# A change to a kernel

A Trainium2 kernel in raw Bass. Each change is traced through the code before it is run; then its result is given, and at the end why.

## The inputs

From the reference program:

~~~python
kernel_name = 'mk_gnn_preln_d1_gnn_r8_a946c1'
~~~

The reference program's inputs, by name, type and shape:

~~~text
x: float32 [12500, 256]
src: int32 [212500]
dst: int32 [212500]
L0_gnn_g0: float32 [256]
L0_gnn_b0: float32 [256]
L0_gnn_W1a: float32 [256, 256]
L0_gnn_b1a: float32 [256]
L0_gnn_g1: float32 [256]
L0_gnn_bt1: float32 [256]
L0_gnn_W1b: float32 [256, 256]
L0_gnn_b1b: float32 [256]
L0_gnn_W2a: float32 [256, 256]
L0_gnn_b2a: float32 [256]
L0_gnn_g2: float32 [256]
L0_gnn_bt2: float32 [256]
L0_gnn_W2b: float32 [256, 256]
L0_gnn_b2b: float32 [256]
~~~

## The kernel

This version passes the check below. Parts that the changes do not touch are left out, as marked.

~~~python
import math
from contextlib import ExitStack
from itertools import islice
import concourse.bass as bass
from concourse import mybir
P = 128
N = 12500
D = 256
E = 212500
KC = D // P
LN_EPS = 1e-5
BN_EPS = 1e-5
NB = (N + P - 1) // P
NPAD = NB * P
LAST = N - (NB - 1) * P
CH = 7
NCH = NB // CH
LB = NCH // 2
NPAIR = NB // 2
PB = 4
DP = 260
PITCH = NB + 2
NPOS = P * PITCH
STRIDES = (4, 5)
TABLE = (1 + len(STRIDES)) * NPOS + 8
LR = 1932
NR = (E + LR - 1) // LR
TAIL = E - (NR - 1) * LR
SORT = 2048
GIVEN = 16 * P
RAW = GIVEN // P
ROWS_OF = [4, 4, 3, 2, 2, 2, 1, 1, 1]
T = len(ROWS_OF)
NT = T * NR
PAIRED = {0: (2, 3), 1: (2, 3), 2: (1, 2), 4: (0, 1), 5: (0, 1), 3: (1,)}
CODED = list(PAIRED)
HOT_AT = {0: 0, 1: 2, 2: 4, 4: 6, 5: 8, 3: 10}
FIRST_AT = {0: 11, 1: 12, 2: 13, 3: 14, 6: 15, 7: 16, 8: 17}
UNITS = 18
PRODUCTS = [([(0, FIRST_AT[t])] if t in FIRST_AT else []) + [(d, HOT_AT[t] + i) for i, d in enumerate(PAIRED.get(t, ()))]
            for t in range(T)]
LAST_PAIRED = max(CODED) + 1
SINGLE = 7
PAIR = 5
SLOT_OVER = [(2 * P, -2.0 ** (32 * 6 - 127)), (3 * P, -2.0 ** (32 * 3 - 127)), (LAST_PAIRED * P, 2.0 ** (32 * 6 - 127))]
SLOT_UNDER = [(2 * P - 1, -2.0 ** (32 * 3 - 127)), (4 * P - 1, 0.0)]
UP = 512
PAD_SRC = 1000 * P + P - 1
SRC_CAP = 13500
REMOVED = float(2 ** 22)
DROPPED = float(2 ** 126)
WHOLE = 1.5 * 2 ** 23
LN_VAR_AT = (12, 47)
LN_REST_AT = (20, 50)
NODES_PER_ROW = LR * N / E
NODE_TOL = 60
LEAST = [g * NODES_PER_ROW - NODE_TOL for g in range(NR)]
BLOCK_END = [max(g for g in range(NR) if LEAST[g] < P * (b + 1)) for b in range(NB)]
BLOCKS_AFTER = [[b for b in range(NB) if BLOCK_END[b] == g] for g in range(NR)]
BLOCKS_REACHED = [min(NB, int(LEAST[g] + 2 * NODE_TOL) // P + 2) for g in range(NR)]
TWICE = 18
ONLY_PAIRS = range(LAST_PAIRED)
ONLY_SINGLES = range(LAST_PAIRED, T)
STORED_FIRST = 3
COPIES_BESIDE = 5
def tiles_of(layer, g):
    return ONLY_PAIRS if layer and g < TWICE else range(T)
TILES = ([(0, g, t) for g in range(NR) for t in range(T)]
         + [(1, g, t) for g in range(TWICE) for t in ONLY_SINGLES]
         + [(1, g, t) for g in range(NR) for t in tiles_of(1, g)])
NUMBER = {tile: k for k, tile in enumerate(TILES)}
def visit(layer, g):
    return layer * (NR + TWICE) + g
def tiles_up_to(layer, g):
    return NUMBER[layer, g, tiles_of(layer, g)[-1]] + 1
RING = 38
LANDINGS = 24
TILE_AT, TILE_BEFORE = [], []
def place_tiles():
    at, holder = 0, [None] * RING
    for k, (_, _, t) in enumerate(TILES):
        n = ROWS_OF[t]
        if at + n > RING:
            at = 0
        TILE_AT.append(at)
        TILE_BEFORE.append(max([h for h in holder[at:at + n] if h is not None] + [k - LANDINGS] * (k >= LANDINGS), default=None))
        holder[at:at + n] = [k] * n
        at += n
place_tiles()
BN_EARLY = max(b for b in range(NB) if BLOCK_END[b - 1] + 4 <= NR - 4)
LAST_PIECES = [(0, 3), (3, 5), (5, 6), (6, 7)]
AT_ONCE = 4
TAKES = NR * RAW // AT_ONCE
QUARTER = 64
# ... lines 95 to 102 left out
ALU = mybir.AluOpType
ACT = mybir.ActivationFunctionType
def build(nc, x, src, dst, g0, b0, W1a, b1a, g1, bt1, W1b, b1b, W2a, b2a, g2, bt2, W2b, b2b, out):
    tables = [nc.dram_tensor(f"node_rows_{i}", (TABLE, DP), F32, kind="Internal").ap() for i in range(2)]
    layers = [(W1a, b1a, g1, bt1, W1b, b1b), (W2a, b2a, g2, bt2, W2b, b2b)]
    ctx = ExitStack()
    with ctx:
        def sb(name, shape, dt=F32):
            return ctx.enter_context(nc.sbuf_tensor(name, shape, dt))
        def pb(name, shape):
            return ctx.enter_context(nc.psum_tensor(name, shape, F32))
        def sem(name):
            return ctx.enter_context(nc.semaphore(name))
# ... lines 116 to 142 left out
        dst_raw = sb("dst_raw", [P, NR * RAW], I16)
        sum_major = sb("sum_major", [P, 2, KC, P])
        iota_row = sb("iota_row", [P, 3 * P])
        part_col = sb("part_col", [P, 1])
# ... lines 147 to 172 left out
        w_b = [sb(f"w_b{i}", [P, KC, D]) for i in range(2)]
        vec = sb("vec", [P, 8, KC])
        bias_b = [sb(f"bias_b{i}", [P, D]) for i in range(2)]
        bn_less = sb("bn_less", [P, KC])
        bn_stats = sb("bn_stats", [P, KC, 3 + NB * 6])
        ln_sum, ln_less, ln_square, ln_var, ln_root, ln_half = [bn_stats[:, 0, i * NB:(i + 1) * NB] for i in range(6)]
        ln_scale, ln_bias = [bn_stats[:, 1, i * NB:(i + 1) * NB] for i in range(2)]
        unread = ([sum_major[:, i, :, :].rearrange("p k f -> p (k f)") for i in range(2)]
                  + [lane_all[:, i * D:(i + 1) * D] for i in range(3)] + [code_all[:, i * D:(i + 1) * D] for i in range(2)])
        bn_square, bn_weight = [bn_stats[:, 1, i * NB:(i + 1) * NB].rearrange("p (k q) -> p k q", k=KC) for i in (2, 3)]
        bn_mv = sb("bn_mv", [P, KC, 2])
        bn_rstd = sb("bn_rstd", [P, KC])
        bn_scale = sb("bn_scale", [P, KC])
        bn_shift = sb("bn_shift", [P, KC])
        bn_var = sb("bn_var", [P, KC])
        bn_root = sb("bn_root", [P, KC])
        bn_half = sb("bn_half", [P, KC])
        shift_row = sb("shift_row", [1, D])
        degree_row = sb("degree_row", [1, 2, P])
        agg_ps = [pb(f"agg_ps{i}", [P, 512]) for i in range(2)]
        tr_ps = [pb(f"tr_ps{i}", [P, 512]) for i in range(2)]
        lane_ps = pb("lane_ps", [P, 512])
        mm_ps = [pb(f"mm_ps{i}", [P, 512]) for i in range(2)]
        set_ps = pb("set_ps", [P, 512])
        pair_ps = tr_ps + mm_ps
        raw_ps = agg_ps + tr_ps + mm_ps + [set_ps, lane_ps]
        x_loaded = [sem(f"x_loaded{i}") for i in range(LB)]
        edges_loaded = sem("edges_loaded")
        consts_loaded = sem("consts_loaded")
        pool_consts = sem("pool_consts")
        pool_setup = sem("pool_setup")
        setup_done = sem("setup_done")
        setup_products = sem("setup_products")
        sort_step = sem("sort_step")
# ... lines 207 to 245 left out
        pair_measured = sem("pair_measured")
        sum_transposed = sem("sum_transposed")
        sum_taken = sem("sum_taken")
        z_done = sem("z_done")
        z_kept = sem("z_kept")
        z_measured = sem("z_measured")
        bn_step = sem("bn_step")
        bn_early = sem("bn_early")
        bn_inverted = sem("bn_inverted")
# ... lines 255 to 261 left out
        def block_of(b):
            return acc[:, bass.ds(b * DP, D)]
        def half_block(b, k):
            return acc[:, bass.ds(b * DP + k * P, P)]
        def chunk_of(c):
            return acc[:, c * (CH * DP):(c + 1) * (CH * DP)].rearrange("p (k f) -> p k f", f=DP)[:, :, 0:D]
        def dram_chunk(dram, c):
            return dram[c * (CH * P):(c + 1) * (CH * P), :].rearrange("(k p) f -> p k f", p=P)
        def short_chunk(dram, sbuf):
            first = (NCH - 1) * CH * P
            cut = first + (CH - 1) * P
            return ((dram[first:cut, :].rearrange("(k p) f -> p k f", p=P), sbuf[:, 0:CH - 1, :]),
                    (dram[cut:N, :], sbuf[0:LAST, CH - 1, :]))
        def x_slot(i):
            return rows[:, i * CH * D:(i + 1) * CH * D].rearrange("p (k f) -> p k f", f=D)
        def at(table, i):
            return table[0:1, bass.ds(i, 1)]
        def tile_rows(k, first, width):
            at_row = (TILE_AT[k] + first) * DP
            return rows[:, at_row:at_row + width]
        def landed(k):
            return 16 * (k // LANDINGS + 1)
        def last_landed(layer, i):
            return landed(max(k for k in range((layer + 1) * NT) if k % LANDINGS == i))
        def by_tile(of, tiles):
            return of[:, :].rearrange("p (g j) -> p j g", j=tiles)
        def bank_tiles(bank):
            return bank[:, :].rearrange("p (j g) -> p j g", g=P)[:, :, 0:NR]
        def places(table, b0, b1):
            return table[0:NPOS, :].rearrange("(p b) f -> p b f", b=PITCH)[:, b0:b1, :]
        def block_rows(b0, b1, step=1):
            return acc[:, :].rearrange("p (b f) -> p b f", f=DP)[:, b0:b1:step, :]
        def strided_places(table, b0, b1):
            for i, stride in enumerate(STRIDES):
                copy = table[(i + 1) * NPOS:(i + 2) * NPOS, :].rearrange("(r p j) f -> r p j f", r=stride, j=PITCH // stride)
                for r in range(stride):
                    first = b0 + (r - b0) % stride
                    n = len(range(first, b1, stride))
                    if n:
                        yield copy[r, :, first // stride:first // stride + n, :], block_rows(first, b1, stride)
        def spare_places(table):
            for b in range(NB, PITCH):
                yield places(table, b, b + 1), block_rows(NB, NB + 1)
                for i, stride in enumerate(STRIDES):
                    copy = table[(i + 1) * NPOS:(i + 2) * NPOS, :].rearrange("(r p j) f -> r p j f", r=stride, j=PITCH // stride)
                    yield copy[b % stride, :, b // stride:b // stride + 1, :], block_rows(NB, NB + 1)
            yield table[TABLE - 8:TABLE, :], acc[0:8, NB * DP:(NB + 1) * DP]
        EDGE_PIECES = ((0, 64), (64, NR - 1 - 64), (NR - 1, 1))
        EDGE_DMAS = 2 * len(EDGE_PIECES)
        CONST_DMAS = 6 + 8
        SPARE = sum(1 for _ in spare_places(tables[0]))
        COPY_DMAS = [sum(1 for _ in strided_places(tables[0], c * CH, (c + 1) * CH)) for c in range(NCH)]
        FIRST_DMAS = [16 * i * (STORED_FIRST + sum(COPY_DMAS[:STORED_FIRST])) for i in (1, 2)]
        TABLE_DMAS = [16 * (NCH - STORED_FIRST + 2 * SPARE), 16 * (2 * (NCH - STORED_FIRST) - 1 + len(LAST_PIECES) + 2 * SPARE)]
        COPIES_DMAS = [16 * i * sum(COPY_DMAS[STORED_FIRST:]) for i in (1, 2)]
        BN = 4
        POOL_LOADED = 5
        POOL_SETUP = 8
        SETUP_PLACES = 8
        SETUP_LANES = 23
        SRC_LIST = [(agg_ps[0], 0, 0, 4), (agg_ps[1], 0, 4, 8), (tr_ps[0], 0, 8, T)]
        LANE_LIST = [(tr_ps[0], 1, 8, T), (tr_ps[1], 0, 0, 4), (mm_ps[0], 0, 4, 8)]
        CODE_PLACES = [(set_ps, 0), (set_ps, 1), (set_ps, 2), (set_ps, 3), (mm_ps[1], 0), (mm_ps[1], 1)]
        def edge_rows(of, at, step, n, width):
            return bass.AP(of.tensor, of.offset + at, [[step, n], [1, width]])
        block = ctx.enter_context(nc.Block())
        @block.sync
        def _(sp):
# ... lines 330 to 332 left out
            for of, to, width in ((dst, dst_int, LR + 1), (src, src_int, LR)):
                for g, n in EDGE_PIECES:
                    width_of = width if g + n < NR else TAIL
                    sp.dma_start(to[g:g + n, 0:width_of], edge_rows(of, g * LR, LR, n, width_of)
                                 ).then_inc(edges_loaded, 16)
# ... lines 338 to 349 left out
            def store_rows(t, c, done, count):
                sp.wait_ge(done, count)
                b0, b1 = c * CH, (c + 1) * CH
                sp.dma_start(places(tables[t], b0, b1), block_rows(b0, b1)
                             ).then_inc(first_stored if c < STORED_FIRST else table_stored, 16)
            def copies_of(t):
                for c in range(NCH):
                    for to, of in strided_places(tables[t], c * CH, (c + 1) * CH):
                        yield to, of, first_stored if c < STORED_FIRST else copies_stored
            def store_last_rows():
                for at_block, end in LAST_PIECES:
                    b0, b1 = (NCH - 1) * CH + at_block, (NCH - 1) * CH + end
                    sp.wait_ge(y_out, b1)
                    sp.dma_start(places(tables[1], b0, b1), block_rows(b0, b1)).then_inc(table_stored, 16)
            def store_last(dram, sbuf, stored, first):
                for at_block, end in LAST_PIECES:
                    sp.wait_ge(y_out, first + (NCH - 1) * CH + end)
                    rows_of = dram[((NCH - 1) * CH + at_block) * P:min(dram.shape[0], ((NCH - 1) * CH + end) * P), :]
                    if rows_of.shape[0] % P:
                        to, of = rows_of, sbuf[0:LAST, at_block, :]
                    else:
                        to, of = rows_of.rearrange("(k p) f -> p k f", p=P), sbuf[:, at_block:end, :]
                    sp.dma_start(to, of).then_inc(stored, 16)
# ... lines 373 to 381 left out
            for i, v in enumerate((g0, b0, b1a, g1, bt1, b2a, g2, bt2)):
                sp.dma_start(vec[:, i, :], v.rearrange("(k p) -> p k", p=P),
                             allow_slow_non_contiguous=True).then_inc(consts_loaded, 16)
            copies = copies_of(1)
# ... lines 386 to 393 left out
            def load_again(c):
                sp.dma_start(x_slot(c % 2), dram_chunk(x, c)).then_inc(x_again[c % 2], 16)
# ... lines 396 to 408 left out
        def _(pool):
# ... lines 410 to 421 left out
            def setup(ins):
                nonlocal done
                ins.then_inc(pool_setup, 1)
                done += 1
# ... lines 426 to 441 left out
            def gather(layer, g, t):
                nonlocal freed
                k = NUMBER[layer, g, t]
                before = TILE_BEFORE[k]
                if before is not None and before + 1 > freed:
                    freed = before + 1
                    pool.wait_ge(tiles_done, freed)
                pool.indirect_dma_start(
                    tile_rows(k, 0, ROWS_OF[t] * DP), None, tables[layer][0:NPOS if layer and g < TWICE and t >= LAST_PAIRED else TABLE, :],
                    bass.IndirectOffsetOnAxis(src_all[:, g * T + t:g * T + t + 1], 0)
                ).then_inc(tile_landed[k % LANDINGS], 16)
# ... lines 453 to 466 left out
        def _(pe):
            pe.sem_inc(y_done, CH)
            pe.sem_inc(sum_transposed, 2)
            pe.wait_ge(setup_done, SETUP_PLACES)
            for of, banks in ((src_rows, raw_ps[0:4]), (dst_rows, raw_ps[4:8])):
                for j in range(RAW):
                    mm = pe.transpose(banks[j // 4][:, (j % 4) * P:(j % 4 + 1) * P], of[:, j * P:(j + 1) * P], ident[:, :])
            mm.then_inc(raw_transposed, 1)
            pe.wait_ge(raw_taken, 1)
            pe.wait_ge(setup_done, SETUP_LANES)
            pe.matmul(agg_ps[0][:, 0:P], ones[:, :], lanes_diag[:, :], start=True, stop=True)
            pe.matmul(agg_ps[0][0:1, P:2 * P], first_block[:, 0:1], ident[:, :], start=True, stop=True
                      ).then_inc(setup_products, 1)
            for b in range(NB):
                pe.wait_ge(h_ready, b // CH + 1)
                for k, bank in enumerate((set_ps, agg_ps[1])):
                    mm = pe.matmul(bank[:, 0:1], half_block(b, k), ones[:, 0:1], start=(b == 0), stop=(b == NB - 1))
            mm.then_inc(bn_summed, 1)
            for q in range(NPAIR):
                if q >= PB:
                    pe.wait_ge(pair_measured, q - PB + 1)
                for u in range(2):
                    for k in range(KC):
                        at_col = (k * 2 + u) * P
                        mm = pe.transpose(pair_ps[q % PB][:, at_col:at_col + P], half_block(2 * q + u, k), ident[:, :])
                mm.then_inc(transposed, 1)
            pe.wait_ge(checks_ready, 1)
# ... lines 494 to 504 left out
            def shift_product():
                pe.wait_ge(consts_loaded, 16 * CONST_DMAS)
                pe.wait_ge(bn_step, BN)
                for k in range(KC):
                    mm = pe.matmul(set_ps[0:1, 0:D], bn_shift[:, k:k + 1], w_a[0][:, k, :], start=(k == 0), stop=(k == KC - 1))
                mm.then_inc(setup_products, 1)
            def walk(layer):
                width = D + 1 if layer == 0 else D
                def sum_tile(layer, g, t, bank, hot, start, stop):
                    k = NUMBER[layer, g, t]
                    pe.wait_ge(tile_landed[k % LANDINGS], landed(k))
                    for n, (row, unit) in enumerate(PRODUCTS[t]):
                        mm = pe.matmul(bank[:, 0:width], hot[:, unit * P:(unit + 1) * P], tile_rows(k, row, width),
                                       start=(start and n == 0), stop=(stop and n == len(PRODUCTS[t]) - 1))
                    mm.then_inc(tiles_done, 1)
                def sum_row(g, beside=()):
                    pe.wait_ge(onehot_ready, visit(layer, g) + 1)
                    for t in tiles_of(layer, g):
                        if t in beside:
                            beside[t]()
                        sum_tile(layer, g, t, agg_ps[g % 2], hots[g % 2], t == 0, t == tiles_of(layer, g)[-1])
                def sum_singles(g):
                    pe.wait_ge(onehot_ready, visit(layer, g - TWICE) + 1)
                    for t in ONLY_SINGLES:
                        sum_tile(layer, g, t, agg_ps[g % 2], hots[g % 2], t == LAST_PAIRED, t == T - 1)
                def transpose_sum(b, par):
                    pe.wait_ge(sum_taken, b + (layer * NB + 1))
                    for k in range(KC):
                        mm = pe.transpose(tr_ps[par][:, k * P:(k + 1) * P], half_block(b, k), ident[:, :])
                    if layer == 0:
                        mm = pe.matmul(tr_ps[par][0:1, D:D + P], acc[:, b * DP + D:b * DP + D + 1], ident[:, :],
                                       start=True, stop=True)
                    mm.then_inc(sum_transposed, 1)
                def first_product(b, par):
                    pe.wait_ge(sum_taken, b + (layer * NB + 3))
                    pe.wait_ge(z_kept, b + (layer * NB + 1))
                    if layer == 0:
                        pe.wait_ge(setup_done, SETUP_LANES + 1)
                    for o in range(KC):
                        to, last = mm_ps[par][:, o * P:(o + 1) * P], o == KC - 1
                        for k in range(KC):
                            mm = pe.matmul(to, w_a[layer][:, k, o * P:(o + 1) * P], sum_major[:, par, k, :],
                                           start=(o == 0 and k == 0), stop=(last and k == KC - 1 and layer == 1),
                                           skip_group_check=True)
                        if layer == 0:
                            mm = pe.matmul(to, shift_row[0:1, o * P:(o + 1) * P], degree_row[0:1, par, :], start=False,
                                           stop=last, skip_group_check=True)
                    mm.then_inc(z_done, 1)
                def sum_complete(b):
                    pe.wait_ge(sums_added, 2 * (visit(layer, BLOCK_END[b]) + 1))
                with pe.If(pe.value_load(is_general[0:1, 0:1], min_val=0, max_val=1) == 0):
                    def complete(b):
                        sum_complete(b)
                        transpose_sum(b, b % 2)
                    def first_products(g):
                        for b in BLOCKS_AFTER[g]:
                            first_product(b, b % 2)
                    def completes(g):
                        for b in BLOCKS_AFTER[g]:
                            complete(b)
# ... lines 565 to 567 left out
                    for g in range(NR):
                        if g < NR - 1:
                            sum_row(g)
                        else:
                            sum_row(g, {1: lambda: completes(NR - 2), 2: lambda: first_products(NR - 3),
                                        4: lambda: first_products(NR - 2)})
# ... lines 574 to 613 left out
            def second_product(layer):
                for b in range(NB):
                    m = layer * NB + b
                    pe.wait_ge(act_ready, m + 1)
                    pe.wait_ge(y_biased, m + 1)
                    for k in range(KC):
                        mm = pe.matmul(mm_ps[b % 2][:, 0:D], act_major[:, b % CH, k, :], w_b[layer][:, k, :],
                                       start=(k == 0), stop=(k == KC - 1))
                    mm.then_inc(y_done, 1)
# ... lines 623 to 627 left out
        def _(act):
            act.sem_inc(z_kept, 2)
            act.sem_inc(sum_taken, 2)
            def ln_sums(i, k):
                act.wait_ge(x_loaded[k], i * (32 if k == LB - 1 else 16) + 16)
                act.wait_ge(ln_squared, i * LB + max(k - 1, 0))
                first = (i * LB + k) * CH
                for b in range(first, first + CH):
                    ins = act.activation(unread[b % CH], block_of(b), ACT.Copy, accum_out=ln_sum[:, b:b + 1])
                ins.then_inc(ln_summed, 1)
                act.wait_ge(ln_summed, i * LB + k + 1)
                act.activation(ln_less[:, first:first + CH], ln_sum[:, first:first + CH], ACT.Copy, scale=-1.0 / D
                               ).then_inc(ln_centred, 1)
            def ln_squares(i, k):
                act.wait_ge(ln_centred, i * LB + k + 1)
                act.wait_ge(ln_squared, i * LB + k)
                first = (i * LB + k) * CH
                for b in range(first, first + CH):
                    ins = act.activation(unread[b % CH], block_of(b), ACT.Square, bias=ln_less[:, b:b + 1],
                                         accum_out=ln_square[:, b:b + 1])
                ins.then_inc(ln_squared, 1)
            def ln_root_of(i):
                half = slice(i * LB * CH, (i + 1) * LB * CH)
                act.wait_ge(ln_measured, i + 1)
                act.activation(ln_root[:, half], ln_var[:, half], ACT.Sqrt).then_inc(ln_rooted, 1)
            def normalize(i):
                act.wait_ge(ln_ready, i + 1)
                for k in range(LB):
                    for u in range(CH):
                        b = (i * LB + k) * CH + u
                        ins = act.activation(block_of(b), block_of(b), ACT.Relu,
                                             bias=ln_bias[:, b:b + 1], scale=ln_scale[:, b:b + 1])
                    ins.then_inc(h_ready, 1)
            def ln_stats_of(i, k0, k1):
                for k in range(k0, k1):
                    if k < LB:
                        ln_sums(i, k)
                    if k:
                        ln_squares(i, k - 1)
# ... lines 667 to 672 left out
            def bn_root_of(which):
                act.wait_ge(bn_step, which * BN + 2)
                act.activation(bn_root[:, :], bn_var[:, :], ACT.Sqrt).then_inc(bn_rooted, 1)
            act.wait_ge(raw_transposed, 1)
            for to, banks in ((src_raw, raw_ps[0:4]), (dst_raw, raw_ps[4:8])):
                for h in range(0, RAW, 4):
                    n = min(4, RAW - h)
                    ins = act.copy(by_tile(to, RAW)[:, h:h + n, :], bank_tiles(banks[h // 4])[:, 0:n, :])
            ins.then_inc(raw_taken, 1)
            ln_root_of(1)
            normalize(1)
            act.wait_ge(bn_summed, 1)
            for k, bank in enumerate((set_ps, agg_ps[1])):
                ins = act.activation(bn_less[:, k:k + 1], bank[:, 0:1], ACT.Copy, scale=-1.0 / N)
            ins.then_inc(bn_centred, 1)
            act.wait_ge(bn_centred, 1)
            for q in range(NPAIR):
# ... lines 690 to 692 left out
                if q >= 3:
                    act.wait_ge(pair_measured, q - 2)
                width = 2 * P if q < NPAIR - 1 else P + LAST
                for k in range(KC):
                    ins = act.activation(unread[2 * (q % 3) + k][:, 0:width], pair_ps[q % PB][:, k * 2 * P:k * 2 * P + width], ACT.Square,
                                         bias=bn_less[:, k:k + 1], accum_out=bn_square[:, k, q:q + 1])
                ins.then_inc(pair_measured, 1)
            act.wait_ge(lists_transposed, 1)
            for to, banks in ((src_all, SRC_LIST), (lane_all, LANE_LIST)):
                for bank, place, first, end in banks:
                    ins = act.copy(by_tile(to, T)[:, first:end, :], bank_tiles(bank)[:, place:place + end - first, :])
            ins.then_inc(lists_ready, 1)
            def add_self(layer):
                width = D + 1 if layer == 0 else D
                act.wait_ge(self_ready, 1)
                act.wait_ge(first_stored, FIRST_DMAS[layer])
                for b in range(NB):
                    if b == STORED_FIRST * CH:
                        act.wait_ge(table_stored, TABLE_DMAS[layer])
                        act.wait_ge(copies_stored, COPIES_DMAS[layer])
                    to = acc[:, b * DP:b * DP + width]
                    act.activation(to, to, ACT.Identity, scale=self_scale[:, 0:1]).then_inc(self_added, 1)
            def dense(layer):
                add_self(layer)
                if layer == 0:
                    bn_root_of(0)
                    act.wait_ge(consts_loaded, 16 * CONST_DMAS)
                bn_root_of(layer + 1)
                act.wait_ge(bn_step, (2 + layer) * BN)
                for b in range(NB):
                    act.wait_ge(y_done, layer * NB + b + 1)
                    for k in range(KC):
                        ins = act.activation(act_major[:, b % CH, k, :], half_block(b, k), ACT.Relu,
                                             bias=bn_shift[:, k:k + 1], scale=bn_scale[:, k:k + 1])
                    ins.then_inc(act_ready, 1)
            dense(0)
            dense(1)
        @block.vector
        def _(dve):
            dve.sem_inc(y_biased, 2)
            def inverse_root(stage, r, half, var, root, before, done):
                if stage == 0:
                    dve.reciprocal(r, root).then_inc(newton_step, 1)
                if stage == 1:
                    dve.wait_ge(newton_step, before + 1)
                    dve.scalar_tensor_tensor(half, var, -0.5, r, ALU.mult, ALU.mult).then_inc(newton_step, 1)
                if stage == 2:
                    dve.wait_ge(newton_step, before + 2)
                    dve.tensor_tensor(half, half, r, ALU.mult).then_inc(newton_step, 1)
                if stage == 3:
                    dve.wait_ge(newton_step, before + 3)
                    dve.scalar_tensor_tensor(r, half, 1.5, r, ALU.add, ALU.mult).then_inc(done, 1)
            def ln_half_of(i):
                return slice(i * LB * CH, (i + 1) * LB * CH)
            def ln_variances(i):
                dve.wait_ge(ln_squared, (i + 1) * LB)
                half = ln_half_of(i)
                dve.tensor_scalar(ln_var[:, half], ln_square[:, half], 1.0 / D, LN_EPS, ALU.mult, ALU.add).then_inc(ln_measured, 1)
            def ln_rest(i, stage):
                half = ln_half_of(i)
                if stage == 0:
                    dve.wait_ge(ln_rooted, i + 1)
                if stage < 4:
                    inverse_root(stage, ln_scale[:, half], ln_half[:, half], ln_var[:, half], ln_root[:, half], 3 * i, ln_scaled)
                if stage == 4:
                    dve.wait_ge(ln_scaled, i + 1)
                    dve.tensor_tensor(ln_bias[:, half], ln_less[:, half], ln_scale[:, half], ALU.mult).then_inc(ln_ready, 1)
            def ln_beside(n):
                for i in range(2):
                    if n == LN_VAR_AT[i]:
                        ln_variances(i)
                    if 0 <= n - LN_REST_AT[i] < 5:
                        ln_rest(i, n - LN_REST_AT[i])
            done = 0
            def setup(ins):
                nonlocal done
                ins.then_inc(setup_done, 1)
                done += 1
            first_dst = dst_rows[:, 0:1]
# ... lines 772 to 778 left out
            setup(dve.scalar_tensor_tensor(src_above, src_above, 0.0, node_steps, ALU.is_equal, ALU.mult))
            dve.wait_ge(setup_done, done)
            setup(dve.tensor_scalar(src_int, src_int, 7, None, ALU.logical_shift_right))
            dve.wait_ge(setup_done, done)
            setup(dve.scalar_tensor_tensor(src_rows, third_ints[:, 0:GIVEN], float(PITCH), src_int, ALU.mult, ALU.add))
            assert done == SETUP_PLACES
# ... lines 785 to 789 left out
            setup(dve.scalar_tensor_tensor(checks[:, 2:3], first_dst, 0.0, ident[:, 0:1], ALU.is_gt, ALU.mult))
            dve.wait_ge(setup_done, done)
            setup(dve.scalar_tensor_tensor(other[:, 0:LR], src_above, 0.0, keys[:, 0:LR], ALU.add, ALU.add,
                                           accum_out=checks[:, 0:1]))
# ... lines 794 to 797 left out
            setup(dve.memset(keys[:, LR:SORT], REMOVED))
            dve.wait_ge(setup_done, done)
            setup(dve.tensor_scalar(checks[:, 3:4], node_off[:, 1:2], float(NODE_TOL * NODE_TOL), None, ALU.is_gt))
            setup(dve.scalar_tensor_tensor(third[:, 0:LR], src_rows[:, 0:LR], float(P), third[:, 0:LR], ALU.mult, ALU.add))
            setup(dve.tensor_scalar(lanes_diag[:, :], ident[:, :], first_lane[:, 0:1], None, ALU.mult))
            assert done == SETUP_LANES
            sorted_to = 0
            def step(ins):
                nonlocal sorted_to
                ins.then_inc(sort_step, 1)
                sorted_to += 1
            def after():
                dve.wait_ge(sort_step, sorted_to)
            dve.wait_ge(setup_done, done)
            step(dve.tensor_tensor(third[:, 0:LR], third[:, 0:LR], node_steps, ALU.subtract))
            after()
            step(dve.scalar_tensor_tensor(keys[:, 0:LR], src_above, -REMOVED, third[:, 0:LR], ALU.mult, ALU.add))
            def sort_rows(beside=None):
                of, to = keys, other
                half, n = 1, 0
                while half < SORT:
                    by = half
                    while by:
                        ins, outs = [t.rearrange("p (n k) -> p n k", k=2 * by) for t in (of, to)]
                        low = ins[:, :, 0:by]
                        high = ins[:, :, 2 * by - 1:by - 1:-1] if by == half else ins[:, :, by:2 * by]
                        after()
                        step(dve.tensor_tensor(outs[:, :, 0:by], low, high, ALU.min))
# ... lines 826 to 950 left out
            setup(dve.tensor_scalar(check_sum[:, :], lane_ps[:, 3 * P:3 * P + 12], 0.0, 0.0, ALU.add, ALU.add,
                                    accum_out=faults[:, 0:1]))
            dve.wait_ge(setup_done, done)
            dve.tensor_scalar(is_general[:, :], faults[0:1, :], 0.5, None, ALU.is_gt)
            dve.tensor_scalar(self_scale[:, :], faults[:, :], 0.5, 1.0, ALU.is_lt, ALU.add).then_inc(self_ready, 1)
# ... lines 956 to 962 left out
            def measure(half, b):
                for k in range(KC):
                    ins = dve.bn_stats(bn_stats[:, k, bass.ds(b * 6 + 3, 6)], half(k))
                return ins
            def place_of(b):
                return (b - BN_EARLY) % NB
            def scale_and_shift(which, gamma, beta):
                if which:
                    dve.wait_ge(bn_early, 4 * which)
                    for k in range(KC):
                        ins = dve.bn_aggr(bn_mv[:, k, :], bn_stats[:, k, 0:3 + (NB - BN_EARLY) * 6])
                else:
                    for k in range(KC):
                        dve.tensor_scalar(bn_weight[:, k, :], bn_square[:, k, :], 1.0 / N, 0.0, ALU.mult, ALU.add,
                                          accum_out=bn_mv[:, k, 1:2])
                    ins = dve.tensor_scalar(bn_mv[:, :, 0], bn_less[:, :], -1.0, None, ALU.mult)
                ins.then_inc(bn_step, 1)
                base = which * BN
                dve.wait_ge(bn_step, base + 1)
                dve.tensor_scalar(bn_var[:, :], bn_mv[:, :, 1], BN_EPS, None, ALU.add).then_inc(bn_step, 1)
                dve.wait_ge(bn_rooted, which + 1)
                for stage in range(4):
                    inverse_root(stage, bn_rstd[:, :], bn_half[:, :], bn_var[:, :], bn_root[:, :], 3 * (2 + which),
                                 bn_inverted)
                dve.wait_ge(bn_inverted, which + 1)
                dve.tensor_tensor(bn_scale[:, :], bn_rstd[:, :], gamma, ALU.mult).then_inc(bn_step, 1)
                dve.wait_ge(bn_step, base + 3)
                dve.scalar_tensor_tensor(bn_shift[:, :], bn_mv[:, :, 0], -1.0, bn_scale[:, :], ALU.mult, ALU.mult
                                         ).then_inc(bn_fold, 1)
                dve.wait_ge(bn_fold, which + 1)
                dve.tensor_tensor(bn_shift[:, :], bn_shift[:, :], beta, ALU.add).then_inc(bn_step, 1)
                dve.wait_ge(bn_step, base + 4)
            def shift_of_h():
                dve.wait_ge(consts_loaded, 16 * CONST_DMAS)
                dve.wait_ge(pair_measured, NPAIR)
                scale_and_shift(0, vec[:, 0, :], vec[:, 1, :])
                dve.wait_ge(setup_products, 3)
                dve.tensor_copy(shift_row[:, :], set_ps[0:1, 0:D]).then_inc(setup_done, 1)
            def place(layer, g):
                hot = hots[g % 2]
                codes = code_all[:, g * len(CODED):(g + 1) * len(CODED)]
                lanes = lane_all[:, g * T:(g + 1) * T]
                dve.tensor_tensor(hot[:, 0:10 * P].rearrange("p (j f) -> p j f", f=2 * P),
                                  codes[:, 0:5].unsqueeze(2).to_broadcast([P, 5, 2 * P]),
                                  lane_ps[:, 0:2 * P].unsqueeze(1).to_broadcast([P, 5, 2 * P]),
                                  ALU.is_equal).then_inc(hot_begun, 1)
                dve.tensor_scalar(hot[:, 10 * P:11 * P], lane_ps[:, 0:P], codes[:, 5:6], None, ALU.is_equal)
                for first, tile, n in ((11, 0, 4), (15, 6, 3))[:1 if len(tiles_of(layer, g)) < T else 2]:
                    dve.tensor_tensor(hot[:, first * P:(first + n) * P].rearrange("p (j f) -> p j f", f=P),
                                      lanes[:, tile:tile + n].unsqueeze(2).to_broadcast([P, n, P]),
                                      lane_ps[:, 0:P].unsqueeze(1).to_broadcast([P, n, P]),
                                      ALU.is_equal)
                dve.wait_ge(hot_begun, layer * NR + g + 1)
                for t in (4, 5):
                    both = hot[:, HOT_AT[t] * P:(HOT_AT[t] + 1) * P]
                    ins = dve.scalar_tensor_tensor(both, lane_ps[:, 0:P], lanes[:, t:t + 1], both, ALU.is_equal, ALU.add)
                ins.then_inc(onehot_ready, 1)
            def place_singles(g):
                lanes = lane_all[:, g * T + LAST_PAIRED:(g + 1) * T]
                n = T - LAST_PAIRED
                dve.tensor_tensor(hots[g % 2][:, FIRST_AT[LAST_PAIRED] * P:(FIRST_AT[LAST_PAIRED] + n) * P].rearrange("p (j f) -> p j f", f=P),
                                  lanes.unsqueeze(2).to_broadcast([P, n, P]),
                                  lane_ps[:, 0:P].unsqueeze(1).to_broadcast([P, n, P]),
                                  ALU.is_equal).then_inc(onehot_ready, 1)
            def begin_walk(layer):
                with dve.If(dve.value_load(is_general[0:1, 0:1], min_val=0, max_val=1) == 0):
                    for g in range(2):
                        if layer:
                            place_singles(g)
                        else:
                            place(layer, g)
            def walk(layer):
                width = D + 1 if layer == 0 else D
                def add_sums(g, tiles, visits):
                    col = dve.value_load(at(group_col, g), min_val=0, max_val=(NB - 1) * DP)
                    dve.wait_ge(tiles_done, tiles)
                    dve.wait_ge(sums_added, 2 * visits)
                    dve.wait_ge(self_added, layer * NB + BLOCKS_REACHED[g])
                    for of, lanes in ((col, in_first), (col + DP, in_second)):
                        to = acc[:, bass.ds(of, width)]
                        dve.scalar_tensor_tensor(to, agg_ps[g % 2][:, 0:width], lanes[:, g:g + 1], to,
                                                 ALU.mult, ALU.add).then_inc(sums_added, 1)
                def add_row(g):
                    add_sums(g, tiles_up_to(layer, g), visit(layer, g))
                def take_sum(b):
                    dve.wait_ge(sum_transposed, layer * NB + b + 3)
                    if layer == 0:
                        dve.tensor_copy(degree_row[0:1, b % 2, :], tr_ps[b % 2][0:1, D:D + P])
                        for k in range(KC):
                            ins = dve.tensor_scalar(sum_major[:, b % 2, k, :], tr_ps[b % 2][:, k * P:(k + 1) * P],
                                                    bn_scale[:, k:k + 1], None, ALU.mult)
                    else:
                        ins = dve.tensor_copy(sum_major[:, b % 2, :, :].rearrange("p k f -> p (k f)"), tr_ps[b % 2][:, 0:D])
                    ins.then_inc(sum_taken, 1)
                def keep_z(b):
                    dve.wait_ge(z_done, layer * NB + b + 1)
                    for k in range(KC):
                        ins = dve.tensor_scalar(half_block(b, k), mm_ps[b % 2][:, k * P:(k + 1) * P],
                                                vec[:, 2 + 3 * layer, k:k + 1], None, ALU.add)
                    ins.then_inc(z_kept, 1)
                def measure_kept(b, at_place):
                    dve.wait_ge(z_kept, b + (layer * NB + 3))
                    return measure(lambda k: half_block(b, k), at_place)
                def sum_early():
                    count = float(BN_EARLY * P)
                    dve.wait_ge(bn_early, 4 * layer + 1)
                    dve.memset(bn_stats[:, :, 0:1], count).then_inc(bn_early, 1)
                    for k in range(KC):
                        ins = dve.bn_aggr(bn_stats[:, k, 1:3], bn_stats[:, k, 3 + (NB - BN_EARLY) * 6:3 + NB * 6])
                    ins.then_inc(bn_early, 1)
                    dve.wait_ge(bn_early, 4 * layer + 3)
                    dve.tensor_scalar(bn_stats[:, :, 2], bn_stats[:, :, 2], count, None, ALU.mult).then_inc(bn_early, 1)
                with dve.If(dve.value_load(is_general[0:1, 0:1], min_val=0, max_val=1) == 0):
                    def blocks(what, g):
                        for b in BLOCKS_AFTER[g] if g >= 0 else []:
                            what(b)
                    def measure_early(b):
                        ins = measure_kept(b, place_of(b))
                        if b == BN_EARLY - 1:
                            ins.then_inc(bn_early, 1)
                    if layer:
                        for g in range(TWICE):
                            add_sums(g, NUMBER[layer, g, T - 1] + 1, visit(layer, g - TWICE))
                            if g + 2 < TWICE:
                                place_singles(g + 2)
                            else:
                                place(layer, g + 2 - TWICE)
                    for g in range(NR - 1):
                        add_row(g)
                        if g + 2 < NR:
                            place(layer, g + 2)
                        if layer == 0 and g == 1:
                            shift_of_h()
                        blocks(keep_z, g - 2)
                        blocks(take_sum, g - 1)
                        blocks(measure_early, g - 4)
                        if g == NR - 4:
                            sum_early()
                    blocks(take_sum, NR - 2)
                    blocks(keep_z, NR - 3)
                    blocks(keep_z, NR - 2)
                    add_row(NR - 1)
                    dve.sem_inc(walks_done, 1)
                    blocks(take_sum, NR - 1)
                    for g in range(NR - 5, NR - 1):
                        blocks(measure_early, g)
                    blocks(keep_z, NR - 1)
                    measure_early(NB - 2)
                with dve.If(dve.value_load(is_general[0:1, 0:1], min_val=0, max_val=1) == 1):
                    if layer == 0:
                        shift_of_h()
                    dve.wait_ge(self_added, (layer + 1) * NB)
                    for i in range(LANDINGS):
                        dve.wait_ge(tile_landed[i], last_landed(layer, i))
                    for q in range(D // QUARTER):
                        wide = QUARTER + (layer == 0 and q == D // QUARTER - 1)
                        quarter = layer * (D // QUARTER) + q
                        if quarter:
                            dve.wait_ge(gen_summed, quarter)
                        dve.memset(rows[:, 0:NB * (QUARTER + 1)], 0.0).then_inc(gen_cols_ready, 1)
                        first_take = quarter * TAKES
                        with dve.Fori(0, TAKES) as take:
                            cols_of = take * AT_ONCE
                            dve.tensor_copy(gen_cols[:, 0:AT_ONCE], src_raw[:, bass.ds(cols_of, AT_ONCE)])
                            dve.memset(work[:, 2 * AT_ONCE * P:2 * AT_ONCE * P + AT_ONCE * (QUARTER + 1)], 0.0)
                            dve.tensor_copy(gen_cols[:, AT_ONCE:2 * AT_ONCE], dst_raw[:, bass.ds(cols_of, AT_ONCE)]
                                            ).then_inc(gen_cols_ready, 1)
                            dve.wait_ge(gen_cols_ready, take + (first_take + quarter + 2))
# ... lines 1131 to 1141 left out
                                of = agg_ps[0][:, 0:AT_ONCE * (QUARTER + 1)].rearrange("p (j f) -> p j f", f=QUARTER + 1)
                                dve.tensor_tensor(gen_rows[:, :, 0:wide], gen_rows[:, :, 0:wide], of[:, :, 0:wide], ALU.add
                                                  ).then_inc(gen_added, 1)
                                dve.wait_ge(gen_added, n + 1)
                            with dve.Fori(0, NB) as i:
                                n = take * (2 * NB) + i + (first_take * 2 * NB + NB)
                                dve.scalar_tensor_tensor(
                                    gen_hot.rearrange("p (j f) -> p j f", f=P),
                                    gen_cols[:, AT_ONCE:2 * AT_ONCE].unsqueeze(2).to_broadcast([P, AT_ONCE, P]),
                                    block_start[:, bass.ds(i, 1)],
                                    iota_row[:, 0:P].unsqueeze(1).to_broadcast([P, AT_ONCE, P]),
                                    ALU.subtract, ALU.is_equal).then_inc(gen_hot_ready, 1)
                                dve.wait_ge(gen_done, n + 1)
                                to = rows[:, bass.ds(i * (QUARTER + 1), wide)]
                                dve.tensor_tensor(to, to, agg_ps[0][:, 0:wide], ALU.add).then_inc(gen_added, 1)
                                dve.wait_ge(gen_added, n + 1)
                        to = acc[:, 0:NB * DP].rearrange("p (b f) -> p b f", f=DP)[:, :, q * QUARTER:q * QUARTER + wide]
                        dve.tensor_tensor(to, to, gen_sums[:, :, 0:wide], ALU.add).then_inc(gen_summed, 1)
                    dve.wait_ge(gen_summed, (layer + 1) * (D // QUARTER))
                    dve.sem_inc(walks_done, 1)
                    for b in range(NB):
                        take_sum(b)
                        keep_z(b)
                        if b == BN_EARLY - 1:
                            measure_kept(b, place_of(b)).then_inc(bn_early, 1)
                            sum_early()
                        elif b < NB - 1:
                            measure_kept(b, place_of(b))
                dve.wait_ge(z_kept, (layer + 1) * NB + 2)
                measure(lambda k: half_block(NB - 1, k)[:, 0:LAST], place_of(NB - 1)).then_inc(z_measured, 1)
            def dense(layer):
                dve.wait_ge(z_measured, layer + 1)
                scale_and_shift(layer + 1, vec[:, 3 + 3 * layer, :], vec[:, 4 + 3 * layer, :])
                for b in range(NB):
                    par, c, u = b % 2, b // CH, b % CH
                    if layer == 1 and u == 0:
                        dve.wait_ge(x_again[c % 2], 16 * (c // 2 + 1 + (c == NCH - 1)))
                    dve.wait_ge(y_done, layer * NB + b + 1 + CH)
                    dve.tensor_tensor(pre_relu[:, par, :], mm_ps[par][:, 0:D], bias_b[layer][:, :], ALU.add
                                      ).then_inc(y_biased, 1)
                    dve.wait_ge(y_biased, layer * NB + b + 3)
                    if layer == 0:
                        dve.tensor_scalar(block_of(b), pre_relu[:, par, :], 0.0, None, ALU.max).then_inc(y_out, 1)
                    else:
                        dve.scalar_tensor_tensor(block_of(b), pre_relu[:, par, :], 0.0, x_slot(c % 2)[:, u, :],
                                                 ALU.max, ALU.add).then_inc(y_out, 1)
# ... lines 1188 to 1195 left out
_INS = ["x", "src", "dst"] + [f"L0_gnn_{n}" for n in
                              ("g0", "b0", "W1a", "b1a", "g1", "bt1", "W1b", "b1b", "W2a", "b2a", "g2", "bt2", "W2b", "b2b")]
def kernel(**inputs):
# ... lines 1199 to 1203 left out
    for name in _INS:
        a = np.ascontiguousarray(inputs[name])
        arrays[f"in_{name}"] = a
        aps.append(nc.dram_tensor(f"in_{name}", a.shape, mybir.dt.from_np(a.dtype), kind="ExternalInput").ap())
    out = nc.dram_tensor("out_0", (N, D), F32, kind="ExternalOutput").ap()
# ... lines 1209 to 1212 left out
~~~

## The check

Each version is built for the chip and then run in the instruction-level simulator with its race detector on. The run must end, and the outputs must be finite and agree with the reference within bounds. A version can fail by a data race, a semaphore race, a deadlock, NaN or inf, wrong values, a read of memory that it has not written, or a refusal by the build. The simulator fills memory that was never written with NaN and refuses most reads of bytes that still belong to an earlier tile.

## Change 1, to the kernel above

~~~diff
--- before.py
+++ after.py
@@ -712,11 +712,36 @@
                         act.wait_ge(copies_stored, COPIES_DMAS[layer])
                     to = acc[:, b * DP:b * DP + width]
                     act.activation(to, to, ACT.Identity, scale=self_scale[:, 0:1]).then_inc(self_added, 1)
+            def take_sum(layer, b):
+                act.wait_ge(sum_transposed, layer * NB + b + 3)
+                if layer == 0:
+                    act.copy(degree_row[0:1, b % 2, :], tr_ps[b % 2][0:1, D:D + P])
+                    for k in range(KC):
+                        ins = act.activation(sum_major[:, b % 2, k, :], tr_ps[b % 2][:, k * P:(k + 1) * P], ACT.Copy,
+                                             scale=bn_scale[:, k:k + 1])
+                else:
+                    ins = act.copy(sum_major[:, b % 2, :, :].rearrange("p k f -> p (k f)"), tr_ps[b % 2][:, 0:D])
+                ins.then_inc(sum_taken, 1)
+            def keep_z(layer, b):
+                act.wait_ge(z_done, layer * NB + b + 1)
+                for k in range(KC):
+                    ins = act.activation(half_block(b, k), mm_ps[b % 2][:, k * P:(k + 1) * P], ACT.Identity,
+                                         bias=vec[:, 2 + 3 * layer, k:k + 1])
+                ins.then_inc(z_kept, 1)
+            def take_and_keep(layer):
+                for b in range(NB - 2):
+                    take_sum(layer, b)
+                    keep_z(layer, b)
+                for what in (take_sum, keep_z):
+                    for b in (NB - 2, NB - 1):
+                        what(layer, b)
             def dense(layer):
                 add_self(layer)
                 if layer == 0:
                     bn_root_of(0)
                     act.wait_ge(consts_loaded, 16 * CONST_DMAS)
+                    act.wait_ge(bn_step, BN)
+                take_and_keep(layer)
                 bn_root_of(layer + 1)
                 act.wait_ge(bn_step, (2 + layer) * BN)
                 for b in range(NB):
@@ -1044,22 +1069,6 @@
                                                  ALU.mult, ALU.add).then_inc(sums_added, 1)
                 def add_row(g):
                     add_sums(g, tiles_up_to(layer, g), visit(layer, g))
-                def take_sum(b):
-                    dve.wait_ge(sum_transposed, layer * NB + b + 3)
-                    if layer == 0:
-                        dve.tensor_copy(degree_row[0:1, b % 2, :], tr_ps[b % 2][0:1, D:D + P])
-                        for k in range(KC):
-                            ins = dve.tensor_scalar(sum_major[:, b % 2, k, :], tr_ps[b % 2][:, k * P:(k + 1) * P],
-                                                    bn_scale[:, k:k + 1], None, ALU.mult)
-                    else:
-                        ins = dve.tensor_copy(sum_major[:, b % 2, :, :].rearrange("p k f -> p (k f)"), tr_ps[b % 2][:, 0:D])
-                    ins.then_inc(sum_taken, 1)
-                def keep_z(b):
-                    dve.wait_ge(z_done, layer * NB + b + 1)
-                    for k in range(KC):
-                        ins = dve.tensor_scalar(half_block(b, k), mm_ps[b % 2][:, k * P:(k + 1) * P],
-                                                vec[:, 2 + 3 * layer, k:k + 1], None, ALU.add)
-                    ins.then_inc(z_kept, 1)
                 def measure_kept(b, at_place):
                     dve.wait_ge(z_kept, b + (layer * NB + 3))
                     return measure(lambda k: half_block(b, k), at_place)
@@ -1093,20 +1102,13 @@
                             place(layer, g + 2)
                         if layer == 0 and g == 1:
                             shift_of_h()
-                        blocks(keep_z, g - 2)
-                        blocks(take_sum, g - 1)
                         blocks(measure_early, g - 4)
                         if g == NR - 4:
                             sum_early()
-                    blocks(take_sum, NR - 2)
-                    blocks(keep_z, NR - 3)
-                    blocks(keep_z, NR - 2)
                     add_row(NR - 1)
                     dve.sem_inc(walks_done, 1)
-                    blocks(take_sum, NR - 1)
                     for g in range(NR - 5, NR - 1):
                         blocks(measure_early, g)
-                    blocks(keep_z, NR - 1)
                     measure_early(NB - 2)
                 with dve.If(dve.value_load(is_general[0:1, 0:1], min_val=0, max_val=1) == 1):
                     if layer == 0:
@@ -1160,8 +1162,6 @@
                     dve.wait_ge(gen_summed, (layer + 1) * (D // QUARTER))
                     dve.sem_inc(walks_done, 1)
                     for b in range(NB):
-                        take_sum(b)
-                        keep_z(b)
                         if b == BN_EARLY - 1:
                             measure_kept(b, place_of(b)).then_inc(bn_early, 1)
                             sum_early()
~~~

### Trace

1. The hunks, in order.
 - ACT gains `take_sum(layer, b)`: waits `sum_transposed`, reads `tr_ps[b % 2]`, writes `degree_row` and `sum_major`, reads `bn_scale`, increments `sum_taken`.
 - ACT gains `keep_z(layer, b)`: waits `z_done`, reads `mm_ps[b % 2]` and `vec`, writes `half_block(b, k)`, increments `z_kept`.
 - ACT gains `take_and_keep`, plus `act.wait_ge(bn_step, BN)` in layer 0.
 - DVE loses both helpers.
 - DVE's ordinary walk loses their calls; `measure_early`, `add_row`, `sum_early` and `walks_done` stay.
 - DVE's general branch loses `take_sum(b)` and `keep_z(b)`.

2. Constants. E = 212500 and LR = 1932 give NR = 110; NB = 98. A row advances 1932·12500/212500 = 113.65 nodes, and `LEAST[g]` is 113.65g − 60. Block 0 ends at g = 1. Near the end, block 94 ends at 107, block 95 at 108, and blocks 96 and 97 both at 109. Any other row ends at most one block, since 113.65 < 128.

3. Are operands written before ACT reads them? `bn_scale` is written with `bn_step` becoming 3 and the final `bn_shift` with 4. ACT passes `bn_root_of(0)` at 2, increments `bn_rooted`, then waits for 4. DVE needs `bn_rooted` 1 in between, which ACT has already issued. `vec` columns 2 and 5 are `b1a` and `b2a`; ACT waits `consts_loaded` first in layer 0, and layer 1 follows it. This step closes on those waits.

4. Can this new early wait hang layer 0? DVE reaches `shift_of_h()` at g = 1, after `add_row(1)` and `place(0, 3)`. ACT has finished `add_self(0)` by its own order and does not yet need any transpose. DVE then waits `setup_products` 3 from PE's `shift_product`, whose call site is left out (`walk` is partly left out). Block 0 is complete only after row 1, and DVE's old first take came at g = 2, after `shift_of_h`. So the old order already could not require a take before this product.

5. Ring of `tr_ps`. `transpose_sum(b)` waits `sum_taken` ≥ b + 1. ACT seeds 2, so block 0 and block 1 need no take, and block 50 needs 49 takes, through block 48. The same bank was last read by take 48. ACT's take 50 waits `sum_transposed` 53 = seed 2 plus 51 transposes. Layer 1, b = 0: 98 + 3 = 101 = 2 + 99. Counts agree, and each bank has a single reader at a time.

6. Ring of `mm_ps`. `first_product(b)` waits `sum_taken` ≥ b + 3, meaning take b, and `z_kept` ≥ b + 1, meaning keep b − 2. `keep_z(b)` waits `z_done` ≥ b + 1. For b = 97 product waits keep 95. PE writes and ACT reads of a bank are therefore ordered; the PSUM collision rule is satisfied.

7. Does ACT's order, take b, keep b, take b + 1, deadlock with PE? Keep b needs product b. Before product b, PE may issue transpose b + 1, needing take b − 1, or even transpose b + 2, needing take b; both are done. Only transpose b + 3 first would block. At row 109, tile 1 issues transpose 95 (needs take 93), tile 2 product 94 (needs take 94), tile 4 product 95 (needs take 95, keep 93). ACT is at take 94, keep 94, take 95, keep 95, which matches.

8. The tail. Rows 109's blocks 96 and 97 may be transposed together. Transpose 97 needs take 95, done. ACT takes 96, takes 97, keeps 96, keeps 97. If PE instead does transpose 96, product 96, transpose 97, product 97, as the left-out general branch may, product 96 needs take 96 and keep 94, transpose 97 needs take 95, and product 97 needs keep 95. Neither order needs keep 96. Both finish.

9. Does DVE wait on work that needs DVE? At iteration g `measure_early` waits z of blocks ended at g − 4. That needs adds through g − 4, all issued, and PE progress limited by `onehot_ready`, already placed through g + 2. At g = 106 `sum_early` needs block `BN_EARLY - 1`, whose end plus 4 is at most 106. After `add_row(109)` DVE waits only on z for blocks whose PE inputs are complete. No cycle appears.

10. Overwrites of `sum_major` and `degree_row`. Take b writes parity b % 2, last read by product b − 2. Keep b − 1 waited `z_done` for product b − 1, and matmuls complete in order. Take 97 follows keep 95, which waited product 95, the last user of parity 1. Also `unread[0]` and `unread[1]` alias `sum_major`: ACT wrote them as scratch in pair measuring, whose `pair_measured` DVE waited before `bn_step`, which ACT waits. Ordered.

11. `acc` now has ACT writing `half_block(b, k)` while DVE runs `add_sums`. Can they meet? Keep b follows product b, take b, transpose b, and `sum_complete(b)` with `sums_added` ≥ 2·(visit(BLOCK_END[b]) + 1). So adds through `BLOCK_END[b]` are complete. Later rows start at node 128(b + 1) or beyond, under the checked `NODE_TOL`; `col` and `col + DP` lie past block b. The add for g = 50 cannot touch a block ended at 49. Self scaling is ordered by `self_added` before those adds. In the general branch, PE's transposes needed an ordering after DVE's `gen_summed` already; that line is left out.

12. Readers of z. `measure_kept` waits `z_kept` ≥ layer·NB + b + 3, seed 2 plus keep b; the final measure waits (layer + 1)·NB + 2, every keep. These waits survived, so crossing engines is covered. `scale_and_shift(1)` overwrites `bn_scale` only after `z_measured`, which follows all keeps and thus all takes. Table stores of layer 0 precede `add_self`'s writes to the stored blocks through `FIRST_DMAS`, `TABLE_DMAS` and `COPIES_DMAS`.

13. Removed neighbours on DVE. `place` overwrites `hots[g % 2]` after `add_row` waited `tiles_done`, and its in-place additions wait `hot_begun`. `sum_early` keeps its own `bn_early` waits. `walks_done` stays after `add_row(109)`, so `rows` is already read; its waiter is left out.

14. Operand legality. ScalarE may read PSUM and write SBUF, with fp32 throughout. Scale and bias may be `[128,1]` per-partition pointers by the Trainium skill's "ScalarE: Activation LUTs". `Identity` with a pointer scale is printed in `add_self`; `Copy` with a pointer scale is new. The skill notes special Copy operand handling without forbidding this, so a small build risk remains. Copy and identity are filler in every table set, so no garbage lookup beside `Sqrt`.

15. Weighing. The riskiest new access is ACT's write of `half_block(b, k)` beside DVE's running sums; `pe.wait_ge(sums_added, 2 * (visit(layer, BLOCK_END[b]) + 1))` followed by the transpose, take and product chain closes it. No cycle or missing wait was found. The forecast is a pass, with residual doubt on the pointer scale for Copy and on the omitted PE lines.

Verdict before the run: it passes the check (chance of passing: 83 in 100).

### Result

The version failed with a data race.

~~~text
RaceCondition: Single-core race (core 0)
READ(shift_row) without proper synchronization with prior op WRITE(shift_row) which is DVE instruction #417, but this READ is only synchronized with DVE instructions through #416.
Prior Instruction I-23909 : DVE TensorCopy wait:S[setup_products]>=3 out=[dt.float32@shift_row_set:[[256, 1], [1, 256]]] in=[dt.float32@set_ps_set:[[512, 1], [1, 256]]]  update:S[setup_done]++1
Current Instruction I-8769 :  PE Matmult out=[dt.float32@mm_ps0_set:[[512, 128], [1, 128]]] in=[dt.float32@degree_row_set:[[256, 1], [1, 128]], dt.float32@shift_row_set:[[256, 1], [1, 128]]] start_tensor_calc=False stop_tensor_calc=False tile_size=(32, 128) tile_position=(0, 0) 
~~~

## Trying a fix

In the message, #417 is DVE's `tensor_copy` into `shift_row`; #416 is as far as PE's read is ordered, and is by the printed order the last `bn_shift` add. The read's guard, `pe.wait_ge(setup_done, SETUP_LANES + 1)`, wants 24. `SETUP_LANES` is 23 and the later `setup` of `check_sum` already supplies the 24th increment, so the copy is at least the 25th. The guard never covered it. DVE's `take_sum`, issued after `shift_of_h`, did so through `sum_taken`; the change moved that increment to ACT, which knows only `bn_step` 4. A repair must order the copy before the product. Raising the count would rest on left-out `setup` calls, so the copy gets its own semaphore with one increment. `degree_row`, `bn_scale` and `vec` have printed waits and need nothing.

~~~diff
--- before.py
+++ after.py
@@ -204,4 +204,5 @@
         setup_done = sem("setup_done")
         setup_products = sem("setup_products")
+        shift_kept = sem("shift_kept")
         sort_step = sem("sort_step")
         checks_ready = sem("checks_ready")
@@ -540,5 +541,5 @@
                     pe.wait_ge(z_kept, b + (layer * NB + 1))
                     if layer == 0:
-                        pe.wait_ge(setup_done, SETUP_LANES + 1)
+                        pe.wait_ge(shift_kept, 1)
                     for o in range(KC):
                         to, last = mm_ps[par][:, o * P:(o + 1) * P], o == KC - 1
@@ -1023,5 +1024,5 @@
                 scale_and_shift(0, vec[:, 0, :], vec[:, 1, :])
                 dve.wait_ge(setup_products, 3)
-                dve.tensor_copy(shift_row[:, :], set_ps[0:1, 0:D]).then_inc(setup_done, 1)
+                dve.tensor_copy(shift_row[:, :], set_ps[0:1, 0:D]).then_inc(shift_kept, 1)
             def place(layer, g):
                 hot = hots[g % 2]
~~~

Each branch runs `shift_of_h` once, so `shift_kept` reaches exactly 1 when the copy completes, and every layer 0 product waits for that. The former take on DVE already required the copy before a product, so no new cycle should arise. One more semaphore is used, and `setup_done` loses its last increment, which a left-out line is unlikely to need. A second race from the move, hidden until now, remains the main doubt. Chance of passing: 83 in 100.

The patched version passed the check.

The pass confirms that ordering the copy before the product suffices; the patched version was not run on a chip. The patch cures the fault. It gives up no part of the change and costs one semaphore. `setup_done` loses an increment, and the forecast guessed that no left-out line needs it. Waiting for `SETUP_LANES + 2` on the old semaphore would also serve if no other left-out `setup` follows the assert.

## Why change 1 failed

The deciding rule: a wait protects a write only if its count cannot be reached without an increment that comes with that write or is ordered after it. The guard on `shift_row` was already short in the passing kernel. What protected the read there was DVE's queue order: `take_sum` followed the copy, so PE's `pe.wait_ge(sum_taken, b + (layer * NB + 3))` covered the copy as well.

A chip is exposed too: the engines are ordered only by semaphores, so PE could use a `shift_row` not yet written. Change 1 was not run on a chip, so whether the timing there would expose it is not known.

The trace in hindsight. Step 6 went wrong by omission: it said PE's and ACT's waits order the banks, and of `first_product` it checked only `sum_taken` and `z_kept`. The third wait, on `setup_done`, was never counted. Step 13, "Removed neighbours on DVE", did not ask what else DVE's `sum_taken` had been proving to PE. Step 4 met `shift_of_h()` and `setup_products` but looked only for a hang, leaving the copy to `shift_row` unvisited.

The printed lines sufficed to see that the wait could pass before the copy. Step 15's "No cycle or missing wait was found" is false in its second half. Recounted, the ring values of steps 5, 7 and 8 hold, as do the block ends of step 2. Step 14's doubt about Copy with a pointer scale did not materialise: the build accepted it, and the patched version passed with it.

To carry over. When a change moves a semaphore's increments to another engine, list every earlier write of the old engine that waiters on it relied on, and recount the absolute value of each direct wait meant to cover such a write.
